# A change to a kernel

A Trainium2 kernel in Tile for eight cores. Each change is traced through the code before it is run; then its result is given, and at the end why.

## The inputs

From the reference program:

~~~python
kernel_name = 'mk_xattn_seq_d2_seqx_r4_e37ab4'
~~~

The reference program's inputs, by name, type and shape, before any split over the cores:

~~~text
x: bfloat16 [32, 128, 512]
ctx_2048: bfloat16 [32, 128, 512]
mask_Bx1xSxS2_ff0: bfloat16 [32, 1, 128, 128]
L0_xattn_w_qk: bfloat16 [128, 128]
L0_xattn_w_v: bfloat16 [128, 128]
L0_xattn_b_v: bfloat16 [128]
L0_xattn_w_t: bfloat16 [128, 128]
L0_xattn_b_t: bfloat16 [128]
L1_xattn_Wq: bfloat16 [512, 512]
L1_xattn_bq: bfloat16 [512]
L1_xattn_Wk: bfloat16 [512, 128]
L1_xattn_bk: bfloat16 [128]
L1_xattn_Wv: bfloat16 [512, 128]
L1_xattn_bv: bfloat16 [128]
L1_xattn_Wo: bfloat16 [512, 512]
L1_xattn_bo: bfloat16 [512]
L1_xattn_gamma: bfloat16 [512]
L1_xattn_beta: bfloat16 [512]
~~~

## The kernel

This version passes the check below. Lines that stand in the diff are not repeated here, as marked.

~~~python
# ... lines 1 to 4 stand in the diff
from concourse.libnrt import (
    PhysicalAddress,
    get_dma_mask_from_physical,
    logical_to_physical_core_id,
)
BF = mybir.dt.bfloat16
F32 = mybir.dt.float32
ACT = mybir.ActivationFunctionType
ALU = mybir.AluOpType
# ... lines 14 to 24 stand in the diff
        "x": (every, None, None),
        "ctx_2048": (every, None, None),
        "mask_Bx1xSxS2_ff0": (every, None, None, None),
    }
def _constants():
    t = np.zeros((128, 546), np.float32)
    p = np.arange(128)
    t[:, 0:128] = np.eye(128)
    t[p % 32 == 0, 128:256] = -1.0
    t[p % 32 == 1, 256:384] = -1.0
    t[0, 384:512] = 1.0
    t[p, 512 + p % 32] = 1.0
    t[p, 544 + (p // 16) % 2] = 0.25
    return t.astype(ml_dtypes.bfloat16)
def kernel(tc, ins, outs):
    nc = tc.nc
    out = outs[0]
    x_in, y_in = ins["x"], ins["ctx_2048"]
    m_in = ins["mask_Bx1xSxS2_ff0"]
    V, S, T, G = nc.vector, nc.scalar, nc.tensor, nc.gpsimd
# ... lines 45 to 52 stand in the diff
        def big():
            return pb.tile([128, 1024], F32, name="big", tag="big")
        def sm(dt=F32, n=512):
            return ps.tile([128, n], dt, name="sm", tag="sm")
        wz = cp.tile([128, 512], BF, name="wz")
        V.memset(wz[:], 0.0)
        def warm(p, n, o=0):
            for _ in range(n):
                T.matmul(p[:, o : o + 512], lhsT=wz[:, 0:128], rhs=wz[:], start=True, stop=True)
        warm(sm(), 4)
        ctab = nc.inline_tensor(_constants(), name="ctab")
        cb = cp.tile([128, 546], BF, name="cb")
        wqk = cp.tile([128, 128], BF, name="wqk")
        wv0 = cp.tile([128, 128], BF, name="wv0")
        wt0 = cp.tile([128, 128], BF, name="wt0")
        bv0 = cp.tile([128, 1], BF, name="bv0")
        brow = cp.tile([128, 256], BF, name="brow")
        bvb = cp.tile([128, 128], BF, name="bvb")
        bqr = cp.tile([4, 8, 16], BF, name="bqr")
        bcol = cp.tile([128, 9], BF, name="bcol")
        xs = [cp.tile([128, 512], BF, name=f"x{b}") for b in range(NB)]
        yp = [cp.tile([128, 2, 512], BF, name=f"y{h}") for h in range(2)]
        ys = [yp[b // 2][:, b % 2, :] for b in range(NB)]
        mr = cp.tile([128, NB, 4, 128], BF, name="mr")
        Wq = cp.tile([128, 4, 512], BF, name="Wq")
        Wk = cp.tile([128, 4, 128], BF, name="Wk")
        Wv = cp.tile([128, 4, 128], BF, name="Wv")
        Wo = cp.tile([128, 4, 512], BF, name="Wo")
        gam = cp.tile([128, 512], BF, name="gam")
        bet = cp.tile([128, 512], BF, name="bet")
        W = {k[len("L1_xattn_"):]: v for k, v in ins.items() if k.startswith("L1_xattn_")}
        sdma, gdma = S.dma_start, G.dma_start
        dma(out=wqk[:], in_=ins["L0_xattn_w_qk"][:, :])
        sdma(out=xs[0][:], in_=x_in[0])
        dma(out=ys[0], in_=y_in[0])
        sdma(out=cb[:], in_=ctab[:])
        dma(out=wt0[:], in_=ins["L0_xattn_w_t"][:, :])
        sdma(out=xs[1][:], in_=x_in[1])
        dma(out=wv0[:], in_=ins["L0_xattn_w_v"][:, :])
        gdma(out=bv0[:], in_=ins["L0_xattn_b_v"][:].unsqueeze(1))
        gdma(out=brow[:, 128:256], in_=ins["L0_xattn_b_t"][:].partition_broadcast(128))
        dma(out=ys[1], in_=y_in[1])
        dma(out=Wk[:], in_=W["Wk"][:, :].rearrange("(c p) n -> p c n", p=128))
        gdma(out=bcol[:, 8:9], in_=W["bk"][:].unsqueeze(1))
        gdma(out=bqr[:], in_=W["bq"][:].rearrange("(k g d) -> g k d", k=8, g=4))
        gdma(out=bvb[:], in_=W["bv"][:].partition_broadcast(128))
        dma(out=Wv[:], in_=W["Wv"][:, :].rearrange("(c p) n -> p c n", p=128))
        dma(out=Wq[:], in_=W["Wq"][:, :].rearrange("(c p) n -> p c n", p=128))
        gdma(out=bcol[:, 4:8], in_=W["bo"][:].rearrange("(c p) -> p c", p=128))
        for j in range(4):
            dma(out=mr[32 * j : 32 * j + 32], in_=m_in[:, 0].rearrange("b (r i) s -> i b r s", i=32))
        dma(out=xs[2][:], in_=x_in[2])
        dma(out=ys[2], in_=y_in[2])
        dma(out=ys[3], in_=y_in[3])
        dma(out=xs[3][:], in_=x_in[3])
        dma(out=Wo[:], in_=W["Wo"][:, :].rearrange("(c p) n -> p c n", p=128))
        dma(out=gam[:], in_=W["gamma"][:].partition_broadcast(128))
        dma(out=bet[:], in_=W["beta"][:].partition_broadcast(128))
        ident = cb[:, 0:128]
# ... lines 112 to 321 stand in the diff
                                 start=True, stop=False)
                    for r in range(4):
                        for j in js:
                            pr = slice(32 * j, 32 * j + 32)
                            T.matmul(tj[j].rearrange("p (g l) -> p g l", g=4)[:, :, 32 * r : 32 * r + 32],
                                     lhsT=mr[pr, b, r, :], rhs=i32[pr].unsqueeze(1).broadcast_to([32, 4, 32]),
# ... lines 328 to 383 stand in the diff
                me = arm.logical
                rank, root = me % NCORES, me - me % NCORES
                here = phys[arm.node_id_4]
                if rank:
                    to = PhysicalAddress.from_phys(here[root], node_id=arm.node_id_4)
                    cc.remote_dma(
                        recv[b][:, rank, :], osb[b][:], remote_sem=cc.sems[b], pid=to.pnc, routing_id=to.rid,
                        dma_engine_mask=get_dma_mask_from_physical(here[me], here[root]))
                else:
                    if b == 0:
                        cc.wait_entry_barrier(synchronizes=[recv[b][:]])
                    total = sum(bin(get_dma_mask_from_physical(here[root + r], here[root])).count("1")
                                for r in range(1, NCORES))
                    dma(out=out[b], in_=osb[b][:])
                    cc.wait_inc(cc.sems[b], total, acquire=[recv[b][:]])
                    dma(out=out.rearrange("(r b) l h -> b l r h", b=NB)[b][:, 1:NCORES, :],
# ... lines 400 to 417 stand in the diff
~~~

## The check

Each version is built for the chip and then run in the instruction-level simulator with its race detector on. The run must end, and the outputs must be finite and agree with the reference within bounds. A version can fail by a data race, a semaphore race, a deadlock, NaN or inf, wrong values, a read of memory that it has not written, or a refusal by the build. The simulator fills memory that was never written with NaN and refuses most reads of bytes that still belong to an earlier tile. Tile gives a tile its slot at its first write; tiles of one tag take their slots in the order in which the code first writes them, while other ready work may be reordered; a deadlock over slots is found when the kernel is built. The race detector takes semaphore waits and drains, with what follows from them, as order. Queue order serves between TensorE's matmuls and transposes, except in the row-tile case below; on another engine it does not order a compute instruction's write after an earlier compute instruction's read, whatever the distance. It also counts as data races, when nothing orders them, two engines on one PSUM bank and 32-partition quadrant, reads included; two matmuls from different row tiles of one tiling mode into one bank and quadrant; and two Pool instructions in which different Q7 cores both read or both write the same 16 partitions, the cores being counted from each operand's start partition. A wait on an engine's compute instruction covers its earlier compute instructions. Most reads of SBUF or PSUM bytes last written under another tensor's name are refused, padding included.

## Change 1, to the kernel above

~~~diff
--- before.py
+++ after.py
@@ -1,4 +1,3 @@
-import heapq
 import ml_dtypes
 import numpy as np
 from concourse import mybir
@@ -14,11 +13,22 @@
 AX = mybir.AxisListType
 PE = mybir.EngineType.PE
 POOL = mybir.EngineType.Pool
+ACTE = mybir.EngineType.Activation
+DVE = mybir.EngineType.DVE
 SP = mybir.EngineType.SP
 NB = 4
 NCORES = 8
-STARTS = (0.0, 2.0, 13.0, 25.0)
-KV = (3.0, 14.0)
+LAST = 2
+ORDER = """
+PA DA K0 PQB Ke0 DQB E10 PR1 C0 M10 E00 Ce0 DR1 PR2 M00 Xp10 kk0 DR2 Xp00 P10 kT0 P00 RI0 VV0 We10 We00 K1 P01
+Ke1 Ve0 P12 We01 U0 E01 We12 K2 M01 Z0 Ke2 E11 S0 Xp01 K3 C1 Ke3 M11 P11 Ce1 E13 H0 We11 kk1 M13 Xp11 VV1 Ve1
+Xp13 P03 RI1 U1 E03 We03 Z1 M03 kT1 E12 S1 Xp03 Q0 M12 Qe0 E02 P13 H1 Xp12 M02 Q1 We13 RI3 N00 Xp02 U3 Nm00
+Qe1 N30 RI2 N10 Nm30 N20 Nm10 P02 We02 Nm20 Z3 U2 N01 S3 X0 Z2 mT0 Nm01 T10 S2 Te10 T00 Te00 H3 N31 H2 N11 Q3
+Nm31 Q2 Nm11 Qe3 N21 Qe2 N03 Nm21 N23 Nm03 T20 X1 Nm23 Te20 N02 mT1 Nm02 N33 T31 Nm33 N13 Te31 Nm13 N32 T11
+Nm32 X3 Te11 T21 N12 mT3 Te21 T01 Nm12 T03 Te01 T13 Te03 T30 Te13 N22 Te30 T23 Nm22 V0 Te23 X2 Vn0 T33 mT2 V1
+Te33 T12 Vn1 A0 Te12 T02 T22 Ae0 Te02 W0 Te22 T32 We0 A1 L0 Te32 V3 Ae1 Vn3 G0 V2 W1 Y0 Vn2 A3 We1 Ae3 A2 L1
+Ae2 W3 G1 W2 We3 Y1 L3 We2 L2 G3 Y3 G2 Y2
+"""
 def input_shard_spec():
     every = ("core_a", "core_b", "hbm")
     return {
@@ -45,8 +55,8 @@
     dma = nc.sync.dma_start
     with (
         tc.sbuf_pool(name="const", bufs=1) as cp,
-        tc.sbuf_pool(name="work", bufs=2) as wp,
-        tc.sbuf_pool(name="att", bufs=6) as ap,
+        tc.sbuf_pool(name="work", bufs=4) as wp,
+        tc.sbuf_pool(name="att", bufs=16) as ap,
         tc.psum_pool(name="pb", bufs=3) as pb,
         tc.psum_pool(name="sm", bufs=2) as ps,
     ):
@@ -112,210 +122,258 @@
         sel = [cb[:, 128:256], cb[:, 256:384]]
         row0 = cb[:, 384:512]
         i32 = cb[:, 512:544]
-        Wk2 = cp.tile([128, 4, 2, 128], BF, name="Wk2")
-        V.memset(Wk2[:], 0.0)
         mhalf = cp.tile([128, 1], F32, name="mhalf")
         V.memset(mhalf[:], -0.5)
         A = cp.tile([128, 128], BF, name="A")
-        p = sm()
-        T.matmul(p[:, 0:128], lhsT=wqk[:], rhs=wqk[:], start=True, stop=True)
-        V.tensor_copy(A[:], p[:, 0:128])
         R = cp.tile([128, 384], BF, name="R")
         bvrep = cp.tile([128, 128], BF, name="bvrep")
+        msk = cp.tile([128, 2], F32, name="msk")
         bkm = cp.tile([128, 2], F32, name="bkm")
         bqf = cp.tile([128, 4], F32, name="bqf")
-        def prep0():
-            p = sm(BF, 1024)
-            T.transpose(p[:, 0:128], wt0[:], ident)
-            V.tensor_copy(R[:, 128:256], p[:, 0:128])
-            V.tensor_copy(R[:, 256:384], ident)
-            V.tensor_copy(bvrep[:], bv0[:].broadcast_to([128, 128]))
-            p = sm()
-            T.matmul(p[:, 0:128], lhsT=wv0[:], rhs=R[:, 128:256], start=True, stop=True)
-            T.matmul(p[:, 128:256], lhsT=bvrep[:], rhs=R[:, 128:256], start=True, stop=True)
-            V.tensor_copy(R[:, 0:128], p[:, 0:128])
-            V.tensor_copy(brow[:, 0:128], p[:, 128:256])
         Wqp = cp.tile([128, 4, 4, 128], BF, name="Wqp")
-        mxs = [cp.tile([128, 4, 4, 32], BF, name=f"mx{i}") for i in range(2)]
+        mxs = [cp.tile([128, 4, 4, 32], BF, name=f"mx{b}") for b in range(NB)]
         vas = [cp.tile([128, 8, 17], BF, name=f"va{b}") for b in range(NB)]
+        osb = [None] * NB
+        recv = [cp.tile([128, NCORES, 512], BF, name=f"recv{b}") for b in range(NB)]
         for t in vas:
             G.memset(t[:], 1.0)
-        for t in mxs:
+        for t in mxs[:2]:
             G.memset(t[:], 0.0)
-        hTs, hBs, kTs, osb = [None] * NB, [None] * NB, [None] * NB, [None] * NB
-        recv = [cp.tile([128, NCORES, 512], BF, name=f"recv{b}") for b in range(NB)]
-        def prep1():
-            for e in range(2):
-                w = Wk2[:, :, e, :].rearrange("p c (j e d) -> p c j e d", j=4, e=2)[:, :, :, e, :]
-                G.tensor_scalar(w, Wk[:].rearrange("p c (j e d) -> p c j e d", j=4, e=2)[:, :, :, e, :],
-                                scalar1=0.25, scalar2=None, op0=ALU.mult)
-            G.tensor_tensor(out=bkm[:], in0=cb[:, 544:546], in1=bcol[:, 8:9].broadcast_to([128, 2]), op=ALU.mult)
-            p = sm(BF, 1024)
-            T.transpose(p[:, 0:4], bqr[:].rearrange("g k d -> g (k d)"), cb[0:4, 0:4])
-            V.tensor_copy(bqf[:], p[:, 0:4])
-        def prep2():
-            for c in range(4):
-                G.tensor_copy(Wqp[:, c].rearrange("p g (k d) -> p g k d", k=8),
-                              Wq[:, c].rearrange("p (k g d) -> p g k d", k=8, g=4))
-        def layer0(b):
+        G.tensor_copy(msk[:], cb[:, 544:546])
+        G.tensor_tensor(out=bkm[:], in0=cb[:, 544:546], in1=bcol[:, 8:9].broadcast_to([128, 2]), op=ALU.mult)
+        for c in range(4):
+            G.tensor_copy(Wqp[:, c].rearrange("p g (k d) -> p g k d", k=8),
+                          Wq[:, c].rearrange("p (k g d) -> p g k d", k=8, g=4))
+        for t in mxs[2:]:
+            G.memset(t[:], 0.0)
+        st = [dict() for _ in range(NB)]
+        kvst = [dict() for _ in range(2)]
+        psum = {}
+        steps = {}
+        def step(name):
+            def put(fn):
+                steps[name] = fn
+                return fn
+            return put
+        def prep_steps():
+            @step("PA")
+            def _():
+                p = psum["PA"] = sm()
+                T.matmul(p[:, 0:128], lhsT=wqk[:], rhs=wqk[:], start=True, stop=True)
+            @step("DA")
+            def _():
+                V.tensor_copy(A[:], psum["PA"][:, 0:128])
+            @step("PR1")
+            def _():
+                p = psum["PR1"] = sm(BF, 1024)
+                T.transpose(p[:, 0:128], wt0[:], ident)
+            @step("DR1")
+            def _():
+                V.tensor_copy(R[:, 128:256], psum["PR1"][:, 0:128])
+                V.tensor_copy(R[:, 256:384], ident)
+                V.tensor_copy(bvrep[:], bv0[:].broadcast_to([128, 128]))
+            @step("PR2")
+            def _():
+                p = psum["PR2"] = sm()
+                T.matmul(p[:, 0:128], lhsT=wv0[:], rhs=R[:, 128:256], start=True, stop=True)
+                T.matmul(p[:, 128:256], lhsT=bvrep[:], rhs=R[:, 128:256], start=True, stop=True)
+            @step("DR2")
+            def _():
+                p = psum["PR2"]
+                V.tensor_copy(R[:, 0:128], p[:, 0:128])
+                V.tensor_copy(brow[:, 0:128], p[:, 128:256])
+            @step("PQB")
+            def _():
+                p = psum["PQB"] = sm(BF, 1024)
+                T.transpose(p[:, 0:4], bqr[:].rearrange("g k d -> g (k d)"), cb[0:4, 0:4])
+            @step("DQB")
+            def _():
+                V.tensor_copy(bqf[:], psum["PQB"][:, 0:4])
+        def l0_steps(b):
+            t = st[b]
             x, y = xs[b], ys[b]
-            yield 0.0
-            p = sm()
-            T.matmul(p[:], lhsT=A[:], rhs=x[:], start=True, stop=True)
-            kp = wp.tile([128, 512], BF, name="kp")
-            S.copy(kp[:], p[:])
-            negm = wp.tile([128, 4], F32, name="negm")
-            rs = wp.tile([128, 4], F32, name="rs")
-            ri = wp.tile([128, 4], BF, name="ri")
-            E = wp.tile([128, 4, 512], BF, name="E")
-            u = wp.tile([128, 4, 129], BF, name="u")
-            w = wp.tile([128, 4, 384], BF, name="w")
-            for h in range(2):
-                yield (0.5, 1.5)[h]
-                e = big()
+            B = str(b)
+            @step("K" + B)
+            def _():
+                p = psum["K" + B] = sm()
+                T.matmul(p[:], lhsT=A[:], rhs=x[:], start=True, stop=True)
+            @step("Ke" + B)
+            def _():
+                t["kp"] = wp.tile([128, 512], BF, name="kp")
+                S.copy(t["kp"][:], psum["K" + B][:])
+                t["negm"] = wp.tile([128, 4], F32, name="negm")
+                t["rs"] = wp.tile([128, 4], F32, name="rs")
+                t["ri"] = wp.tile([128, 4], BF, name="ri")
+                t["E"] = wp.tile([128, 4, 512], BF, name="E")
+                t["u"] = wp.tile([128, 4, 129], BF, name="u")
+            def energy(h):
+                H = str(h) + B
+                @step("E" + H)
+                def _():
+                    e = psum["E" + H] = big()
+                    for i in range(2):
+                        n = 2 * h + i
+                        T.matmul(e[:, 512 * i : 512 * i + 512], lhsT=y[:, 128 * n : 128 * n + 128],
+                                 rhs=t["kp"][:], start=True, stop=True)
+                @step("M" + H)
+                def _():
+                    V.tensor_reduce(out=t["negm"][:, 2 * h : 2 * h + 2],
+                                    in_=psum["E" + H][:].rearrange("p (a n) -> p a n", a=2),
+                                    axis=AX.X, op=ALU.max, negate=True)
+                @step("Xp" + H)
+                def _():
+                    for i in range(2):
+                        n = 2 * h + i
+                        S.activation(out=t["E"][:, n, :], in_=psum["E" + H][:, 512 * i : 512 * i + 512], func=ACT.Exp,
+                                     bias=t["negm"][:, n : n + 1], scale=1.0, accum_out=t["rs"][:, n : n + 1])
+                @step("P" + H)
+                def _():
+                    p = psum["P" + H] = big()
+                    for i in range(2):
+                        n = 2 * h + i
+                        o = 512 * i
+                        T.matmul(p[:, o : o + 384], lhsT=x[:, 128 * n : 128 * n + 128], rhs=R[:], start=True, stop=False)
+                        T.matmul(p[:, o : o + 256], lhsT=row0, rhs=brow[:], start=False, stop=True)
+                @step("We" + H)
+                def _():
+                    if "w" not in t:
+                        t["w"] = wp.tile([128, 4, 384], BF, name="w")
+                    src = psum["P" + H][:].rearrange("p (a n) -> p a n", a=2)[:, :, 0:384]
+                    if b == 0 and h == 0:
+                        V.tensor_copy(t["w"][:, 2 * h : 2 * h + 2, :], src)
+                    else:
+                        S.copy(t["w"][:, 2 * h : 2 * h + 2, :], src)
+            energy(0)
+            energy(1)
+            @step("RI" + B)
+            def _():
+                with nc.allow_low_precision("row sums are scaled consistently in bf16"):
+                    V.reciprocal(t["ri"][:], t["rs"][:])
+                V.tensor_copy(t["u"][:, :, 128], t["ri"][:])
+            @step("U" + B)
+            def _():
+                V.tensor_tensor(out=t["u"][:, :, 0:128], in0=t["w"][:, :, 0:128],
+                                in1=t["ri"][:].unsqueeze(2).broadcast_to([128, 4, 128]), op=ALU.mult)
+            @step("Z" + B)
+            def _():
+                z = psum["Z" + B] = big()
+                for m in range(4):
+                    o = 512 * (m // 2) + 129 * (m % 2)
+                    for n in range(4):
+                        T.matmul(z[:, o : o + 129], lhsT=t["E"][:, n, 128 * m : 128 * m + 128], rhs=t["u"][:, n, :],
+                                 start=(n == 0), stop=(n == 3))
+            @step("S" + B)
+            def _():
+                z = psum["Z" + B]
+                zv = z[:].rearrange("p (a n) -> p a n", a=2)[:, :, 0:258].rearrange("p a (c k) -> p a c k", c=2)
+                cs = wp.tile([128, 4], F32, name="cs")
+                V.tensor_scalar(cs[:].rearrange("p (a c) -> p a c", a=2), zv[:, :, :, 128],
+                                scalar1=1e-7, scalar2=-1.0, op0=ALU.add, op1=ALU.mult)
+                V.reciprocal(cs[:], cs[:])
+                t["s"] = wp.tile([128, 4, 128], BF, name="s")
+                for m in range(4):
+                    o = 512 * (m // 2) + 129 * (m % 2)
+                    V.scalar_tensor_tensor(out=t["s"][:, m, :], in0=z[:, o : o + 128], scalar=cs[:, m : m + 1],
+                                           in1=t["w"][:, m, 128:256], op0=ALU.mult, op1=ALU.add)
+            @step("H" + B)
+            def _():
+                hT = t["hT"] = cp.tile([128, 4, 128], BF, name=f"hT{b}")
+                V.scalar_tensor_tensor(out=hT[:], in0=t["s"][:], scalar=0.0, in1=t["w"][:, :, 256:384],
+                                       op0=ALU.max, op1=ALU.add)
+                t["hB"] = cp.tile([128, 4, 128], BF, name=f"hB{b}")
+                G.tensor_tensor(out=t["hB"][:], in0=hT[:],
+                                in1=bcol[:, 4:8].unsqueeze(2).broadcast_to([128, 4, 128]), op=ALU.add)
+        def kv_steps(h):
+            t = kvst[h]
+            H = str(h)
+            @step("C" + H)
+            def _():
+                p = psum["C" + H] = sm(BF, 1024)
+                for c in range(4):
+                    for i in range(2):
+                        T.transpose(p[:, 256 * c + 128 * i : 256 * c + 128 * i + 128],
+                                    yp[h][:, i, 128 * c : 128 * c + 128], ident)
+            @step("Ce" + H)
+            def _():
+                t["cT"] = cp.tile([128, 4, 2, 128], BF, name=f"cT{h}")
+                S.copy(t["cT"][:].rearrange("p c i s -> p (c i s)"), psum["C" + H][:])
+            @step("kk" + H)
+            def _():
+                p = psum["kk" + H] = sm()
+                for c in range(4):
+                    T.matmul(p[:, 0:256], lhsT=Wk[:, c, :], rhs=t["cT"][:, c].rearrange("p i s -> p (i s)"),
+                             start=(c == 0), stop=(c == 3))
+            @step("kT" + H)
+            def _():
+                kT = cp.tile([128, 2, 2, 128], BF, name=f"kT{h}")
+                for e in range(2):
+                    S.activation(out=kT[:, :, e, :], in_=psum["kk" + H][:, 0:256].rearrange("p (i s) -> p i s", i=2),
+                                 func=ACT.Identity, bias=bkm[:, e : e + 1], scale=msk[:, e : e + 1])
                 for i in range(2):
-                    n = 2 * h + i
-                    T.matmul(e[:, 512 * i : 512 * i + 512], lhsT=y[:, 128 * n : 128 * n + 128],
-                             rhs=kp[:], start=True, stop=True)
-                V.tensor_reduce(out=negm[:, 2 * h : 2 * h + 2],
-                                in_=e[:].rearrange("p (a n) -> p a n", a=2),
-                                axis=AX.X, op=ALU.max, negate=True)
+                    st[2 * h + i]["kT"] = kT[:, i]
+            @step("VV" + H)
+            def _():
+                p = psum["VV" + H] = sm()
                 for i in range(2):
-                    n = 2 * h + i
-                    S.activation(out=E[:, n, :], in_=e[:, 512 * i : 512 * i + 512], func=ACT.Exp,
-                                 bias=negm[:, n : n + 1], scale=1.0, accum_out=rs[:, n : n + 1])
-            for h in range(2):
-                yield (2.5, 4.0)[h]
-                if b == 0 and h == 0:
-                    prep0()
-                p = big()
+                    for c in range(4):
+                        T.matmul(p[:, 128 * i : 128 * i + 128], lhsT=t["cT"][:, c, i, :], rhs=Wv[:, c, :],
+                                 start=(c == 0), stop=(c == 3))
+            @step("Ve" + H)
+            def _():
+                p = psum["VV" + H]
                 for i in range(2):
-                    n = 2 * h + i
-                    o = 512 * i
-                    T.matmul(p[:, o : o + 384], lhsT=x[:, 128 * n : 128 * n + 128], rhs=R[:], start=True, stop=False)
-                    T.matmul(p[:, o : o + 256], lhsT=row0, rhs=brow[:], start=False, stop=True)
-                src = p[:].rearrange("p (a n) -> p a n", a=2)[:, :, 0:384]
-                if b == 0 and h == 0:
-                    V.tensor_copy(w[:, 2 * h : 2 * h + 2, :], src)
-                else:
-                    S.copy(w[:, 2 * h : 2 * h + 2, :], src)
-            yield 5.5
-            with nc.allow_low_precision("row sums are scaled consistently in bf16"):
-                V.reciprocal(ri[:], rs[:])
-            V.tensor_copy(u[:, :, 128], ri[:])
-            V.tensor_tensor(out=u[:, :, 0:128], in0=w[:, :, 0:128],
-                            in1=ri[:].unsqueeze(2).broadcast_to([128, 4, 128]), op=ALU.mult)
-            z = big()
-            for m in range(4):
-                o = 512 * (m // 2) + 129 * (m % 2)
-                for n in range(4):
-                    T.matmul(z[:, o : o + 129], lhsT=E[:, n, 128 * m : 128 * m + 128], rhs=u[:, n, :],
-                             start=(n == 0), stop=(n == 3))
-            yield 7.0
-            zv = z[:].rearrange("p (a n) -> p a n", a=2)[:, :, 0:258].rearrange("p a (c k) -> p a c k", c=2)
-            cs = wp.tile([128, 4], F32, name="cs")
-            V.tensor_scalar(cs[:].rearrange("p (a c) -> p a c", a=2), zv[:, :, :, 128],
-                            scalar1=1e-7, scalar2=-1.0, op0=ALU.add, op1=ALU.mult)
-            V.reciprocal(cs[:], cs[:])
-            s = wp.tile([128, 4, 128], BF, name="s")
-            for m in range(4):
-                o = 512 * (m // 2) + 129 * (m % 2)
-                V.scalar_tensor_tensor(out=s[:, m, :], in0=z[:, o : o + 128], scalar=cs[:, m : m + 1],
-                                       in1=w[:, m, 128:256], op0=ALU.mult, op1=ALU.add)
-            hT = cp.tile([128, 4, 128], BF, name=f"hT{b}")
-            V.scalar_tensor_tensor(out=hT[:], in0=s[:], scalar=0.0, in1=w[:, :, 256:384],
-                                   op0=ALU.max, op1=ALU.add)
-            hB = cp.tile([128, 4, 128], BF, name=f"hB{b}")
-            G.tensor_tensor(out=hB[:], in0=hT[:], in1=bcol[:, 4:8].unsqueeze(2).broadcast_to([128, 4, 128]), op=ALU.add)
-            hTs[b], hBs[b] = hT, hB
-        def kv(h):
-            yield 0.0
-            cT = cp.tile([128, 4, 2, 128], BF, name=f"cT{h}")
-            p = sm(BF, 1024)
-            for c in range(4):
-                for i in range(2):
-                    T.transpose(p[:, 256 * c + 128 * i : 256 * c + 128 * i + 128],
-                                yp[h][:, i, 128 * c : 128 * c + 128], ident)
-            S.copy(cT[:].rearrange("p c i s -> p (c i s)"), p[:])
-            yield 1.5
-            if h == 0:
-                prep1()
-            p = sm()
-            for e in range(2):
-                for c in range(4):
-                    T.matmul(p[:, 256 * e : 256 * e + 256], lhsT=Wk2[:, c, e, :],
-                             rhs=cT[:, c].rearrange("p i s -> p (i s)"), start=(c == 0), stop=(c == 3))
-            kT = cp.tile([128, 2, 2, 128], BF, name=f"kT{h}")
-            for e in range(2):
-                S.activation(out=kT[:, :, e, :], in_=p[:, 256 * e : 256 * e + 256].rearrange("p (i s) -> p i s", i=2),
-                             func=ACT.Identity, bias=bkm[:, e : e + 1], scale=1.0)
-            yield 3.0
-            p = sm()
-            for i in range(2):
-                for c in range(4):
-                    T.matmul(p[:, 128 * i : 128 * i + 128], lhsT=cT[:, c, i, :], rhs=Wv[:, c, :],
-                             start=(c == 0), stop=(c == 3))
-            for i in range(2):
-                b = 2 * h + i
-                kTs[b] = kT[:, i]
-                V.tensor_tensor(out=vas[b][:, :, 0:16],
-                                in0=p[:, 128 * i : 128 * i + 128].rearrange("p (k d) -> p k d", k=8),
-                                in1=bvb[:].rearrange("p (k d) -> p k d", k=8), op=ALU.add)
-            if h == 0:
-                prep2()
-        qTs, mTs, ats = [None] * NB, [None] * NB, [None] * NB
-        halves = (range(2), range(2, 4))
-        def layer1n(b):
-            yield 8.5
-            hT, kT, mx = hTs[b], kTs[b], mxs[b % 2]
-            p = sm()
-            for g in range(4):
-                for c in range(4):
-                    T.matmul(p[:, 128 * g : 128 * g + 128], lhsT=Wqp[:, c, g, :], rhs=hT[:, c, :],
-                             start=(c == 0), stop=(c == 3))
-            qT = wp.tile([128, 4, 128], BF, name="qT")
-            for g in range(4):
-                S.activation(out=qT[:, g, :], in_=p[:, 128 * g : 128 * g + 128], func=ACT.Identity,
-                             bias=bqf[:, g : g + 1], scale=1.0)
-            qTs[b] = qT
-            for gp in range(2):
-                for js in halves:
-                    yield 10.0 + 3.0 * gp + 1.5 * (js[0] // 2)
-                    ts = {jp: big() for jp in sorted({j // 2 for j in js})}
+                    V.tensor_tensor(out=vas[2 * h + i][:, :, 0:16],
+                                    in0=p[:, 128 * i : 128 * i + 128].rearrange("p (k d) -> p k d", k=8),
+                                    in1=bvb[:].rearrange("p (k d) -> p k d", k=8), op=ALU.add)
+        def l1_steps(b):
+            t = st[b]
+            B = str(b)
+            mx, va = mxs[b], vas[b]
+            @step("Q" + B)
+            def _():
+                p = psum["Q" + B] = sm()
+                for g in range(4):
+                    for c in range(4):
+                        T.matmul(p[:, 128 * g : 128 * g + 128], lhsT=Wqp[:, c, g, :], rhs=t["hT"][:, c, :],
+                                 start=(c == 0), stop=(c == 3))
+            @step("Qe" + B)
+            def _():
+                t["qT"] = wp.tile([128, 4, 128], BF, name="qT")
+                for g in range(4):
+                    S.activation(out=t["qT"][:, g, :], in_=psum["Q" + B][:, 128 * g : 128 * g + 128], func=ACT.Identity,
+                                 bias=bqf[:, g : g + 1], scale=1.0)
+            def scores(i):
+                gp, jp = i // 2, i % 2
+                I = str(i) + B
+                js = (2 * jp, 2 * jp + 1)
+                @step("N" + I)
+                def _():
+                    p = psum["N" + I] = big()
                     for r in range(4):
                         for j in js:
                             pr = slice(32 * j, 32 * j + 32)
                             o = 512 * (j % 2)
-                            T.matmul(ts[j // 2][32 * r : 32 * r + 32, o : o + 512], lhsT=i32[pr, :],
+                            T.matmul(p[32 * r : 32 * r + 32, o : o + 512], lhsT=i32[pr, :],
                                      rhs=mr[pr, b, r, :].unsqueeze(1).broadcast_to([32, 4, 128]),
                                      start=True, stop=False, tile_position=(32 * j, 32 * r))
                     for gg in range(2):
                         for j in js:
                             pr = slice(32 * j, 32 * j + 32)
                             o = 512 * (j % 2) + 256 * gg
-                            T.matmul(ts[j // 2][:, o : o + 256], lhsT=qT[pr, 2 * gp + gg, :],
-                                     rhs=kT[pr].rearrange("p e s -> p (e s)"), start=False, stop=(gg == 1))
-                    for jp in ts:
-                        V.tensor_reduce(
-                            out=mx[:, 2 * gp : 2 * gp + 2, 2 * jp : 2 * jp + 2, 0:2].rearrange("p g j e -> p j g e"),
-                            in_=ts[jp][:].rearrange("p (j g e s) -> p j g e s", j=2, g=2, e=2),
-                            axis=AX.X, op=ALU.max)
-            yield 16.5
-            p = sm(BF, 1024)
-            for g in range(4):
-                T.transpose(p[:, 128 * g : 128 * g + 128], mx[:, g].rearrange("p j e -> p (j e)"), ident)
-            mT = wp.tile([128, 512], BF, name="mT")
-            S.copy(mT[:], p[:, 0:512])
-            mTs[b] = mT
-        def layer1t(b):
-            yield 17.5
-            kT, va, qT, mT = kTs[b], vas[b], qTs[b], mTs[b]
-            ET = {}
-            for e in range(2):
-                for js in halves:
-                    yield 18.0 + 3.0 * e + 1.5 * (js[0] // 2)
-                    ts = {jp: big() for jp in sorted({j // 2 for j in js})}
-                    tj = {j: ts[j // 2][:, 512 * (j % 2) : 512 * (j % 2) + 512] for j in js}
+                            T.matmul(p[:, o : o + 256], lhsT=t["qT"][pr, 2 * gp + gg, :],
+                                     rhs=t["kT"][pr].rearrange("p e s -> p (e s)"), start=False, stop=(gg == 1))
+                @step("Nm" + I)
+                def _():
+                    V.tensor_reduce(
+                        out=mx[:, 2 * gp : 2 * gp + 2, 2 * jp : 2 * jp + 2, 0:2].rearrange("p g j e -> p j g e"),
+                        in_=psum["N" + I][:].rearrange("p (j g e s) -> p j g e s", j=2, g=2, e=2),
+                        axis=AX.X, op=ALU.max)
+                @step("T" + I)
+                def _():
+                    e = gp
+                    p = psum["T" + I] = big()
+                    qT, kT = t["qT"], t["kT"]
+                    tj = {j: p[:, 512 * (j % 2) : 512 * (j % 2) + 512] for j in js}
                     for j in js:
                         pr = slice(32 * j, 32 * j + 32)
                         T.matmul(tj[j], lhsT=kT[pr, e, :], rhs=qT[pr].rearrange("p g l -> p (g l)"),
@@ -328,56 +386,89 @@
                                      start=False, stop=False)
                     for j in js:
                         pr = slice(32 * j, 32 * j + 32)
-                        T.matmul(tj[j], lhsT=sel[e][pr, :], rhs=mT[pr, :], start=False, stop=True)
-                    for i in ts:
-                        Ex = ap.tile([128, 2, 4, 128], BF, name="ET", tag="ET")
-                        S.activation(out=Ex[:].rearrange("p a g l -> p (a g l)"), in_=ts[i][:], func=ACT.Exp)
-                        for a in range(2):
-                            ET[4 * i + 2 * a + e] = Ex[:, a]
-            yield 24.0
-            t = big()
-            tv = t[:].rearrange("p (a n) -> p a n", a=2)[:, :, 0:272].rearrange("p a (h d) -> p a h d", h=16)
-            for k in (0, 2, 4, 6, 1, 3, 5, 7):
+                        T.matmul(tj[j], lhsT=sel[e][pr, :], rhs=t["mT"][pr, :], start=False, stop=True)
+                @step("Te" + I)
+                def _():
+                    Ex = ap.tile([128, 2, 4, 128], BF, name="ET", tag="ET")
+                    S.activation(out=Ex[:].rearrange("p a g l -> p (a g l)"), in_=psum["T" + I][:], func=ACT.Exp)
+                    for a in range(2):
+                        t["ET", 4 * jp + 2 * a + gp] = Ex[:, a]
+            for i in range(4):
+                scores(i)
+            @step("X" + B)
+            def _():
+                p = psum["X" + B] = sm(BF, 1024)
                 for g in range(4):
-                    h = 4 * k + g
-                    T.matmul(tv[:, h // 16, h % 16, :], lhsT=ET[k][:, g, :], rhs=va[:, k, :], start=True, stop=True)
-            rd = wp.tile([128, 2, 16], F32, name="rd")
-            V.reciprocal(rd[:], tv[:, :, :, 16])
-            at = wp.tile([128, 2, 16, 16], BF, name="at")
-            V.tensor_tensor(out=at[:], in0=tv[:, :, :, 0:16],
-                            in1=rd[:].unsqueeze(3).broadcast_to([128, 2, 16, 16]), op=ALU.mult)
-            ats[b] = at
-        def layer1o(b):
-            yield 25.5
-            hB, at = hBs[b], ats[b]
-            atf = at[:].rearrange("p a h d -> p (a h d)")
-            p = sm(BF, 1024)
-            for c in range(4):
-                T.transpose(p[:, 128 * c : 128 * c + 128], atf[:, 128 * c : 128 * c + 128], ident)
-            aT = wp.tile([128, 4, 128], BF, name="aT")
-            S.copy(aT[:].rearrange("p c l -> p (c l)"), p[:, 0:512])
-            yield 26.5
-            p = sm()
-            for c in range(4):
-                T.matmul(p[:], lhsT=aT[:, c, :], rhs=Wo[:, c, :], start=(c == 0), stop=False)
-            for c in range(4):
-                T.matmul(p[:, 128 * c : 128 * c + 128], lhsT=hB[:, c, :], rhs=ident, start=False, stop=(c == 3))
-            st = wp.tile([128, 6], F32, name="st")
-            V.bn_stats(st[:], p[:])
-            mv = wp.tile([128, 2], F32, name="mv")
-            V.bn_aggr(mv[:], st[:])
-            rstd = wp.tile([128, 1], F32, name="rstd")
-            V.tensor_scalar(rstd[:], mv[:, 1:2], scalar1=1e-6, scalar2=None, op0=ALU.add)
-            G.tensor_tensor(rstd[:], rstd[:], mhalf[:], op=ALU.pow)
-            nb = wp.tile([128, 1], F32, name="nb")
-            G.tensor_scalar(nb[:], mv[:, 0:1], scalar1=rstd[:, 0:1], scalar2=-1.0, op0=ALU.mult, op1=ALU.mult)
-            yn = wp.tile([128, 512], BF, name="yn")
-            S.activation(out=yn[:], in_=p[:], func=ACT.Identity, bias=nb[:, 0:1], scale=rstd[:, 0:1])
-            X = V if b == NB - 1 else G
-            X.tensor_tensor(out=yn[:], in0=yn[:], in1=gam[:], op=ALU.mult)
-            o = cp.tile([128, 512], BF, name=f"o{b}")
-            X.tensor_tensor(out=o[:], in0=yn[:], in1=bet[:], op=ALU.add)
-            osb[b] = o
+                    T.transpose(p[:, 128 * g : 128 * g + 128], mx[:, g].rearrange("p j e -> p (j e)"), ident)
+            @step("mT" + B)
+            def _():
+                t["mT"] = wp.tile([128, 512], BF, name="mT")
+                S.copy(t["mT"][:], psum["X" + B][:, 0:512])
+            @step("V" + B)
+            def _():
+                p = psum["V" + B] = big()
+                t["tv"] = p[:].rearrange("p (a n) -> p a n", a=2)[:, :, 0:272].rearrange("p a (h d) -> p a h d", h=16)
+                for k in (0, 2, 4, 6, 1, 3, 5, 7):
+                    for g in range(4):
+                        h = 4 * k + g
+                        T.matmul(t["tv"][:, h // 16, h % 16, :], lhsT=t["ET", k][:, g, :], rhs=va[:, k, :],
+                                 start=True, stop=True)
+            @step("Vn" + B)
+            def _():
+                tv = t["tv"]
+                rd = wp.tile([128, 2, 16], F32, name="rd")
+                V.reciprocal(rd[:], tv[:, :, :, 16])
+                t["at"] = wp.tile([128, 2, 16, 16], BF, name="at")
+                V.tensor_tensor(out=t["at"][:], in0=tv[:, :, :, 0:16],
+                                in1=rd[:].unsqueeze(3).broadcast_to([128, 2, 16, 16]), op=ALU.mult)
+            @step("A" + B)
+            def _():
+                atf = t["at"][:].rearrange("p a h d -> p (a h d)")
+                p = psum["A" + B] = sm(BF, 1024)
+                for c in range(4):
+                    T.transpose(p[:, 128 * c : 128 * c + 128], atf[:, 128 * c : 128 * c + 128], ident)
+            @step("Ae" + B)
+            def _():
+                t["aT"] = wp.tile([128, 4, 128], BF, name="aT")
+                S.copy(t["aT"][:].rearrange("p c l -> p (c l)"), psum["A" + B][:, 0:512])
+            @step("W" + B)
+            def _():
+                p = psum["W" + B] = sm()
+                for c in range(4):
+                    T.matmul(p[:], lhsT=t["aT"][:, c, :], rhs=Wo[:, c, :], start=(c == 0), stop=False)
+                for c in range(4):
+                    T.matmul(p[:, 128 * c : 128 * c + 128], lhsT=t["hB"][:, c, :], rhs=ident, start=False, stop=(c == 3))
+            @step("We" + B)
+            def _():
+                t["xo"] = wp.tile([128, 512], BF, name="xo")
+                S.copy(t["xo"][:], psum["W" + B][:])
+            @step("L" + B)
+            def _():
+                sx = wp.tile([128, 6], F32, name="sx")
+                V.bn_stats(sx[:], t["xo"][:])
+                t["mv"] = wp.tile([128, 2], F32, name="mv")
+                V.bn_aggr(t["mv"][:], sx[:])
+                t["rstd"] = wp.tile([128, 1], F32, name="rstd")
+                V.tensor_scalar(t["rstd"][:], t["mv"][:, 1:2], scalar1=1e-6, scalar2=None, op0=ALU.add)
+            @step("G" + B)
+            def _():
+                G.tensor_tensor(t["rstd"][:], t["rstd"][:], mhalf[:], op=ALU.pow)
+            @step("Y" + B)
+            def _():
+                yn = wp.tile([128, 512], BF, name="yn")
+                V.tensor_scalar(yn[:], t["xo"][:], scalar1=t["mv"][:, 0:1], scalar2=t["rstd"][:, 0:1],
+                                op0=ALU.subtract, op1=ALU.mult)
+                X = V if b == LAST else G
+                X.tensor_tensor(out=yn[:], in0=yn[:], in1=gam[:], op=ALU.mult)
+                o = cp.tile([128, 512], BF, name=f"o{b}")
+                X.tensor_tensor(out=o[:], in0=yn[:], in1=bet[:], op=ALU.add)
+                osb[b] = o
+        prep_steps()
+        for b in range(NB):
+            l0_steps(b)
+            l1_steps(b)
+        for h in range(2):
+            kv_steps(h)
         def wave(cc, b):
             phys = [[logical_to_physical_core_id(l, par, trn_type="TRN2") for l in range(128)] for par in range(4)]
             for arm in tc.SwitchCoreId([POOL, SP]):
@@ -400,18 +491,8 @@
                         in_=recv[b][:, 1:NCORES, :])
         with tc.collective(replica_groups=[list(range(NCORES))], shared_outs=[r[:] for r in recv],
                            sems=NB) as cc:
-            def batch(b):
-                yield from layer0(b)
-                yield from layer1n(b)
-                yield from layer1t(b)
-                yield from layer1o(b)
-                wave(cc, b)
-            streams = [(t, i, g) for i, (t, g) in enumerate(
-                [(STARTS[b], batch(b)) for b in range(NB)] + [(KV[h], kv(h)) for h in range(2)])]
-            order = [(t + next(g), i, t, g) for t, i, g in streams]
-            heapq.heapify(order)
-            while order:
-                _, i, t, g = heapq.heappop(order)
-                dt = next(g, None)
-                if dt is not None:
-                    heapq.heappush(order, (t + dt, i, t, g))
+            with tc.manual_schedule(engines={PE, ACTE, DVE}):
+                for name in ORDER.split():
+                    steps[name]()
+                    if name[0] == "Y":
+                        wave(cc, int(name[1:]))
~~~

### Trace

1. Hunks in order.
- Imports: `heapq` goes; `ACTE`, `DVE`, `LAST = 2` and the `ORDER` string arrive; `STARTS` and `KV` go.
- Pools: `work` bufs 2 to 4, `att` bufs 6 to 16. PSUM is unchanged: `pb` 3 slots of 4096 B (6 banks), `sm` 2 slots of 2048 B (2 banks).
- Prep: `Wk2` goes, `msk` arrives, `mxs` grows from 2 to 4, and the GpSimd preparation is hoisted.
- Layer 0, kv and layer 1 become named closures; `psum`, `st` and `kvst` carry the tiles.
- kv: one 256-column product; the mask moves into the activation's `scale`.
- Layer 1 tail: `xo` is copied out of PSUM, statistics come from `xo`, normalisation moves to VectorE.
- Driver: `tc.manual_schedule(engines={PE, ACTE, DVE})` walks `ORDER`; `wave` follows each `Y`.

2. Is there space? `const`, per partition: constants, inputs and weights through `bet` about 28,500 B; `A`, `R`, `bvrep` 1,280; `Wqp` 4,096; `mxs` 4,096; `vas` 1,088; `recv` 32,768; `hT` and `hB` 8,192; `cT` 4,096; `kT` 2,048; `o` 4,096. That is about 90,300 B. One `work` set: `E` 4,096, `w` 3,072, `u` 1,032, eight 1 KiB tiles (`kp`, `s`, `qT`, `mT`, `at`, `aT`, `xo`, `yn`) and small ones, about 16.8 KB; times 4 is about 67 KB. `att` is 16 x 2,048 = 32,768. The total is near 190 KB. The Trainium skill's SBUF page leaves about 208 KiB (212,992 B), so it fits by over 20 KB.

3. Can a work slot be reused too early? Each `work` tag has one tile per batch, 4 tiles in 4 slots. `ET` has 4 x 4 = 16 tiles in 16 slots. No SBUF slot is recycled, so neither deadlock nor stale data arises there.

4. Does pinned order deadlock on `sm`? It is enough that the reader of tile n-2 stands earlier in `ORDER`. The sequence after the warm tile: PA, K0, PQB (DA done), PR1 (Ke0 done), C0 (DQB), PR2 (DR1), kk0 (Ce0), VV0 (DR2), K1 (kT0), K2 (Ve0), K3 (Ke1), C1 (Ke2), kk1 (Ke3), VV1 (Ce1), Q0 (kT1), Q1 (Ve1), X0 (Qe0), Q3 (Qe1), Q2 (mT0), X1 (Qe3), X3 (Qe2), X2 (mT1), A0 (mT3), W0 (mT2), A1 (Ae0), W1 (We0), A3 (Ae1), A2 (We1), W3 (Ae3), W2 (Ae2). Every named reader stands before its writer. The tightest is A2: `A3 We1 Ae3 A2`, with We1 ahead.

5. The same for `big`, tile n against n-3. First trips: E10, E00, P10; P00 needs M10 and Xp10; P01 needs M00 and Xp00; P12 needs We10; E01 needs We00; Z0 needs We01; E11 needs We12; P11 needs Xp01; E13 needs S0. All precede.
Middle: P03 (Xp11), E03 (We11), Z1 (Xp13), E12 (We03), E02 (Xp03), P13 (S1), N00 (Xp12), N30 (Xp02), N10 (We13), N20 (Nm00), P02 (Nm30), Z3 (Nm10), N01 (Nm20), Z2 (We02), T10 (S3), T00 (Nm01), N31 (S2), N11 (Te10), N21 (Te00), N03 (Nm31), N23 (Nm11), T20 (Nm21), N02 (Nm03), N33 (Nm23), T31 (Te20), N13 (Nm02), N32 (Nm33), T11 (Te31).
Last: T21 (Nm13), N12 (Nm32), T01 (Te11), T03 (Te21), T13 (Nm12), T30 (Te01), N22 (Te03), T23 (Te13), V0 (Te30), T33 (Nm22), V1 (Te23), T12 (Vn0), T02 (Te33), T22 (Vn1), T32 (Te12), V3 (Te02), V2 (Te22). All precede; the emitted order is itself a topological order, so no slot cycle forms.

6. Does a step read a tile not yet produced? PR2 follows DR1; P10 follows `DR2`, so `R` and `brow[:, 0:128]` are complete. RI0 follows Xp10 and Xp00; U0 follows We10 and We00; Z3 follows U3; Z2 follows U2. Q3 and Q2 follow H3 and H2. X2 follows Nm02, Nm32, Nm12 and Nm22; T12 follows mT2. V0 follows Te10, Te00, Te20, Te30; V2 follows Te12, Te02, Te22, Te32. N01 has kT0, and N03 and N02 have kT1. No dictionary key is missing.

7. Do names collide? Layer 0 uses `"We" + H` with two digits, layer 1 `"We" + B` with one. `"V" + B` and `"VV" + H` differ, as do `"P" + H` and `PR1`. Only Y steps begin with Y. Closures are built inside `energy(h)` and `scores(i)`, so no late binding picks up a wrong index; `b` comes from the parameter of `l1_steps`.

8. Is the new k right? Formerly `Wk2` kept columns with parity e, times 0.25. Now `scale=msk[:, e : e + 1]`, where `t[p, 544 + (p // 16) % 2] = 0.25`. Output partition p is column p of `Wk`, so parity of p//16 selects the same columns and the rest become 0. The bias `bkm` has the same mask. The Trainium skill's ScalarE page gives `func(scale * in + bias)` with per-partition operands. `msk` is F32 and written by GpSimd from `cb`; equal algebra.

9. Do `mxs[2:]` pads hold data? `for t in mxs[2:]: G.memset(t[:], 0.0)` writes all of each; `Nm` later writes columns 0:2, and X reads all 32. Written first, under that name.

10. PSUM hazards. In N, `js` holds two row tiles j, and `o = 512 * (j % 2)` gives each its own bank; the next user of that slot waits for the reduction. T splits the same way through `tj`. Within E, Xp needs `negm` from M, which separates the VectorE and ScalarE reads. VV's second `start` clears the bank's bits after group 0 is finished, leaving data intact. L now reads `xo` in SBUF rather than the bank.

11. Is the tail legal? `V.tensor_scalar(yn[:], t["xo"][:], scalar1=t["mv"]..., scalar2=t["rstd"]...)` has two F32 [P, 1] scalars of one dtype, as required. (x - mean) * rstd equals the old bias form. `xo` in bf16 adds a rounding near 2^-9 relative, like the bf16 `yn`. The GpSimd `pow` lies between L and Y as a tracked dependency.

12. Waves run for b = 0, 1, 3, 2. Batch 0 remains first, so `if b == 0: cc.wait_entry_barrier` still comes first. Each wave has its own `cc.sems[b]` and `recv[b]`, so order 3 before 2 mixes no counts. All cores run the same order. `SwitchCoreId([POOL, SP])` uses neither pinned engine; how the builder nests it in a manual schedule is not shown.

13. Hoisted GpSimd work depends only on input DMAs, memsets and `cb`; nothing there waits on the pinned streams, so no cycle is added.

14. No fault was found. The riskiest new access is the reuse of `big` slots under pinned order, closed by the readers standing ahead of every writer in `ORDER`; the residual doubts are the block inside the manual schedule and the extra rounding. The forecast is a pass.

Verdict before the run: it passes the check (chance of passing: 84 in 100).

### Result

The version passed the check.

## Why change 1 passed

A near version deadlocked:

~~~text
concourse.bass_interp.DeadlockException: Deadlock detected!
Tile ET_1011 (needed by I-1012, InstActivation from kernel.py::393) is waiting for a slot of tag 'ET' (without tag= or offset=, a tile's tag is its name) of pool 'att' (bufs=8); all of that tag's slots are held by ET_672, ET_687, ET_829, ET_887, ET_922, ET_952, ET_981, ET_996.
Tile big_1042 (needed by I-1043, InstMatmult from kernel.py::414) is waiting for a slot of tag 'big' (without tag= or offset=, a tile's tag is its name) of pool 'pb' (bufs=3); all of that tag's slots are held by big_1028, big_983, big_998.
If the tiles on a line above must be live at the same time, raise bufs= for their tag or give some of them another tag.
[cut]
~~~

From that version to this one:

~~~diff
--- before.py
+++ after.py
@@ -57,5 +57,5 @@
         tc.sbuf_pool(name="const", bufs=1) as cp,
         tc.sbuf_pool(name="work", bufs=4) as wp,
-        tc.sbuf_pool(name="att", bufs=8) as ap,
+        tc.sbuf_pool(name="att", bufs=16) as ap,
         tc.psum_pool(name="pb", bufs=3) as pb,
         tc.psum_pool(name="sm", bufs=2) as ps,
~~~

The place most likely to break is the supply of slots for `ET` under a pinned order. `with tc.manual_schedule(engines={PE, ACTE, DVE}):` issues the steps as `ORDER` lists them. Each `Te` step first writes one `ET` tile, four per batch and sixteen in all, and a batch's four are read only by its `V` step.

Up to `V0`, the order runs Te10, Te00, Te20, Te31, Te11, Te21, Te01, Te03, Te13, Te30. Te30 is only the fourth tile of batch 0, so before `V0` ten tiles are live and none can be freed.

With `bufs=8` the ninth, Te13, has no slot. The message agrees: `ET_1011` waits while eight `ET` tiles hold `att`. ScalarE is stuck at that activation, so the later Te30 cannot come and `V0` cannot free anything. The second line, a `big` tile waiting on three held ones, likely follows: `T` tiles whose `Te` is the stuck one or sits behind it.

`tc.sbuf_pool(name="att", bufs=16) as ap` gives every `ET` tile its own slot. The rule that a tile takes a slot at its first write comes from the check's text, and that eight `ET` tiles still hold theirs comes from the message. `big` and `sm` need no more slots, since their readers precede each reuse in `ORDER`.

On a chip. No chip run of this version is shown, and a pass in the simulator leaves that open.

The trace in hindsight. The forecast was right. Step 3 decided it: "`ET` has 4 x 4 = 16 tiles in 16 slots" is the line the near version breaks; the trace did not count how many are live at once, which is ten before `V0`. Steps 4 and 5 close the PSUM slots; their sequences recount correctly against `ORDER`. Step 4's "The tightest is A2" is false, without harm: PR2 has its reader DR1 directly ahead of it in `ORDER`, while A2 has one step between.

Step 3 is false in "Each `work` tag has one tile per batch, 4 tiles in 4 slots" for no tag: each of them is created once per batch, so it stands. Step 2's total stays well below the limit.

Step 12 left open how the `SwitchCoreId` block nests in the manual schedule, and step 11 the extra bf16 rounding; the run settles both for the simulator only.

To carry over. When a Tile kernel's engine order is pinned by hand, count for each tag how many tiles are live at once, first written and not yet freed, at every point of the order, and compare the largest count with `bufs`, for SBUF tags as well as PSUM ones.
